# A change to a kernel

A Trainium2 kernel in raw Bass. Each change is traced through the code before it is run; then its result is given, and at the end why.

## The inputs

The reference program's inputs, by name, type and shape:

~~~text
L0_attn_x: float32 [1, 4096, 256]
L0_attn_W_kqv: float32 [256, 768]
L0_ffn_gate_weight: float32 [64, 256]
L0_ffn_e_bias: float32 [64]
L0_ffn_w1: float32 [64, 128, 256]
L0_ffn_w2: float32 [64, 256, 128]
L0_ffn_w3: float32 [64, 128, 256]
L0_ffn_shared_gate: float32 [256, 256]
L0_ffn_shared_up: float32 [256, 256]
L0_ffn_shared_down: float32 [256, 256]
L0_c: float32 [1, 256]
L0_wmod: float32 [256, 1536]
L1_attn_w_q: float32 [16, 16, 16]
L1_attn_w_k: float32 [16, 16, 16]
L1_attn_w_v: float32 [16, 16, 16]
L1_ffn_Wq: float32 [256, 512]
L1_ffn_Wk: float32 [256, 512]
L1_ffn_Wv: float32 [256, 512]
L1_ffn_Wqa: float32 [256, 64]
L1_ffn_Wqb: float32 [64, 512]
L1_ffn_Wka: float32 [256, 64]
L1_ffn_Wkb: float32 [64, 512]
L1_ffn_Wg1a: float32 [256, 16]
L1_ffn_Wg1b: float32 [16, 512]
L1_ffn_bg1: float32 [512]
L1_ffn_Wg2a: float32 [256, 16]
L1_ffn_Wg2b: float32 [16, 512]
L1_ffn_bg2: float32 [512]
L1_ffn_We: float32 [256, 4]
L1_ffn_Wga: float32 [256, 64]
L1_ffn_Wgb: float32 [64, 512]
L1_ffn_norm_w: float32 [64]
L1_ffn_Wo: float32 [512, 256]
L1_c: float32 [1, 256]
L1_wmod: float32 [256, 1536]
~~~

## The kernel

This version passes the check below. Parts that the changes do not touch are left out, as marked.

~~~python
from contextlib import ExitStack, contextmanager
import concourse.bass as bass
from concourse import mybir
P = 128
T = 4096
D = 256
KD = D // P
NT = T // P
CH = 512
NC = T // CH
TC = CH // P
LN_EPS = 1e-5
# ... lines 13 to 20 left out
SA, CA, GA, SB, CB, GB = range(6)
E = 64
# ... lines 23 to 25 left out
TOPK = 8
# ... lines 27 to 34 left out
def fresh_semaphores(nc, prefix):
    taken = []
    def sem(name):
        taken.append(nc.alloc_semaphore(prefix + name))
        return taken[-1]
    yield sem
    nc.clear_and_free_semaphores(taken)
    nc.all_engine_barrier()
def hold(eng, semaphore, value, passed):
    eng.wait_ge(semaphore, value)
    eng.sem_inc(passed, 1)
def modulation(nc, mod, ident, identb, c_in, w_in):
    with ExitStack() as ctx:
        sb = lambda n, s, d=F32: ctx.enter_context(nc.sbuf_tensor("mod_" + n, s, d))
        sem = ctx.enter_context(fresh_semaphores(nc, "mod_"))
# ... lines 50 to 59 left out
        ps = [[ctx.enter_context(nc.psum_tensor(f"ps_mod{l}{n}", [P, CH], F32)) for n in range(3)] for l in range(2)]
        c_loaded, w_loaded, c_exped, ones_set, id_clear, wide_ready, mod_summed, dve_step, ident_set = (
            sem(n) for n in ("c_loaded", "w_loaded", "c_exped", "ones_set", "id_clear", "wide_ready", "mod_summed",
                             "dve_step", "ident_set"))
        with nc.Block() as block:
# ... lines 65 to 79 left out
            def _(act):
                act.wait_ge(c_loaded, 32)
                act.activation(c_exp[:, :, :], c_col[:, :, :], ACT.Exp, scale=-1.0).then_inc(c_exped, 1)
            @block.vector
            def _(dve):
                n = [0]
                def link(ins):
                    n[0] += 1
                    ins.then_inc(dve_step, 1)
                    dve.wait_ge(dve_step, n[0])
# ... lines 90 to 133 left out
AUX = BIAS + 2 * NPR
LAID = AUX + NPART * HD0
KROWS = AUX + 3 * HD0
def norm_chunk(dve, step, passed, base, x, stats, aggr, rstd, h, scale, shift, order=lambda ap: ap, out=None):
    for j in range(TC):
        last = dve.bn_stats(stats[:, j, :], x[:, j, :])
# ... lines 140 to 142 left out
        last = dve.bn_aggr(aggr[:, j, :], stats[:, j, :])
    last.then_inc(step, 1)
    dve.wait_ge(step, base + 2)
    dve.tensor_scalar_add(rstd[:, :], aggr[:, :, 1], LN_EPS).then_inc(step, 1)
    dve.wait_ge(step, base + 4)
    dve.reciprocal(rstd[:, :], rstd[:, :]).then_inc(step, 1)
    dve.wait_ge(step, base + 5)
    for j in range(TC):
        last = dve.tensor_scalar(h[:, j, :], x[:, j, :], aggr[:, j, 0:1], rstd[:, j:j + 1], ALU.subtract, ALU.mult)
# ... lines 152 to 154 left out
    dve.tensor_tensor(h[:, :, :], h[:, :, :], wide(scale), ALU.mult).then_inc(step, 1)
    dve.wait_ge(step, base + 7)
    dve.tensor_tensor(h[:, :, :] if out is None else out, order(h[:, :, :]), order(wide(shift)),
                      ALU.add).then_inc(step, 1)
    dve.wait_ge(step, base + 8)
NORM_STEPS = 8
def sqrt_chunk(act, step, base, rstd):
    act.wait_ge(step, base + 3)
    act.activation(rstd[:, :], rstd[:, :], ACT.Sqrt).then_inc(step, 1)
# ... lines 164 to 171 left out
def project_heads(nc, xres, mod, ident, x_in, w_in, q_laid, k_laid, v_aug, k_aux, q_aux):
    with ExitStack() as ctx:
        sb = lambda n, s, d=F32: ctx.enter_context(nc.sbuf_tensor("proj_" + n, s, d))
        pb = lambda n, s, d=F32: ctx.enter_context(nc.psum_tensor("proj_" + n, s, d))
        sem = ctx.enter_context(fresh_semaphores(nc, "proj_"))
# ... lines 177 to 179 left out
        stats, aggr, rstd = sb("stats", [P, TC, 6]), sb("aggr", [P, TC, 2]), sb("rstd", [P, TC])
# ... lines 181 to 185 left out
        w_loaded, aux_set = sem("w_loaded"), sem("aux_set")
        x_loaded = [sem(f"x_loaded{i}") for i in range(2)]
        norm_step, hT_summed, hT_copied, dve_passed, sp_passed = (
            sem(n) for n in ("norm_step", "hT_summed", "hT_copied", "dve_passed", "sp_passed"))
        qk_summed, qk_high, qk_parts, v_set, v_summed, v_copied = (
            sem(n) for n in ("qk_summed", "qk_high", "qk_parts", "v_set", "v_summed", "v_copied"))
        parts_stored = [sem(f"parts_stored{b}") for b in range(4)]
        v_stored = [sem(f"v_stored{i}") for i in range(2)]
        NB = 4
        cols = [D, D + P, 0, P]
        with nc.Block() as block:
            @block.sync
            def _(sp):
                x_view = x_in.rearrange("a (n p) d -> p (a n) d", p=P)
                sp.dma_start(w[:, :, :], w_in.rearrange("(k p) n -> p k n", p=P)).then_inc(w_loaded, 16)
                with sp.Fori(0, NC // 2) as t:
                    for i in range(2):
                        sp.wait_ge(x_loaded[i], 16 * t)
                        tiles = bass.ds((2 * t + i) * TC, TC)
                        sp.dma_start(xres[:, tiles, :], x_view[:, tiles, :]).then_inc(x_loaded[i], 16)
                for laid, aux in ((k_laid, k_aux), (q_laid, q_aux)):
                    sp.dma_start(laid[:, 0:AUX, :], aux).then_inc(aux_set, 16)
                with sp.Fori(0, NC) as c:
                    for b in range(NB):
                        laid = q_laid if b < 2 else k_laid
                        hold(sp, qk_parts, NB * (c + 1) + b + 1, sp_passed)
                        for i in range(NPART):
                            rows = laid[b % 2 * (H0 // 2):(b % 2 + 1) * (H0 // 2), AUX + i * HD0:AUX + (i + 1) * HD0,
                                        bass.ds(c * CH, CH)]
                            sp.dma_start(rows, parts[b][:, i, :].bitcast(F32)).then_inc(parts_stored[b], 16)
# ... lines 216 to 226 left out
            def _(act):
# ... lines 228 to 232 left out
                def chunk(c, t, i, another):
                    for b in range(NB):
                        act.wait_ge(qk_summed, NB * c + b + 1)
                        act.wait_ge(parts_stored[b], 16 * NPART * c)
                        act.activation(parts[b][:, 0, :], psQ[b][:, :], ACT.Copy,
                                       scale=SCALE0 if b < 2 else 1.0).then_inc(qk_high, 1)
# ... lines 239 to 261 left out
            def _(dve):
                dve.sem_inc(qk_parts, NB)
# ... lines 264 to 268 left out
                def chunk(c, t, i, another):
                    for b in range(NB):
                        dve.wait_ge(qk_high, NB * c + b + 1)
                        dve.scalar_tensor_tensor(out=parts[b][:, 1, :], in0=psQ[b][:, :],
                                                 scalar=SCALE0 if b < 2 else 1.0, in1=parts[b][:, 0, :].bitcast(F32),
                                                 op0=ALU.mult, op1=ALU.subtract).then_inc(qk_parts, 1)
# ... lines 275 to 280 left out
            def _(pe):
                pe.sem_inc(hT_summed, KD)
                pe.sem_inc(v_summed, 2)
# ... lines 284 to 321 left out
class Chain:
    def __init__(self, eng, semaphore, base=0, passed=None, always=False):
        self.eng, self.semaphore, self.base, self.n, self.passed, self.always = eng, semaphore, base, 0, passed, always
    def __call__(self, ins, held=False):
        self.n += 1
        ins.then_inc(self.semaphore, 1)
        self.eng.wait_ge(self.semaphore, self.base + self.n)
        if self.passed is not None and (held or self.always):
            self.eng.sem_inc(self.passed, 1)
class Routing:
    def __init__(self, keep):
        sb = lambda n, s, d=F32: keep("route_" + n, s, d)
        ngt = TC * NGRP
        self.pay, self.tok = sb("pay", [P, TC, PAY]), sb("tok", [P, TC * D])
        self.o = [sb(f"o{g}", [P, CH]) for g in range(NG)]
        self.wr, self.bias = sb("wr", [P, KD, E]), sb("e_bias_wide", [P, E])
        self.rden, self.stats = sb("rden", [P, TC, H0]), sb("stats", [P, TC, 6])
        self.aggr, self.rstd = sb("aggr", [P, TC, 2]), sb("rstd", [P, TC])
        self.scores, self.biased = sb("scores", [P, TC, E]), sb("biased", [P, TC, E])
# ... lines 341 to 346 left out
        self.best, self.mask, self.maskb = sb("best", [P, TC, TOPK]), sb("mask", [P, TC, E]), sb("maskb", [P, TC, E], BF16)
        self.wsum, self.ranks = sb("wsum", [P, TC]), sb("ranks", [P, 2, TC, E])
        self.key8, self.none8 = sb("key8", [P, TC, TOPK]), sb("none8", [P, TC, TOPK])
        self.now = sb("now", [P, TC, TOPK], I32)
        self.taken, self.first_row, self.spare = sb("taken", [P, E]), sb("first_row", [P, E]), sb("spare", [P, 1])
        self.below = sb("below", [P, NGRP, NGRP])
        self.prior, self.onesb = sb("prior", [P, P], BF16), sb("onesb", [P, P], BF16)
        self.power, self.eps = sb("power", [P, TC]), sb("eps", [P, TC])
    def heads(self):
        return self.tok[:, :].rearrange("p (n d) -> p n d", n=TC)
    def turned(self):
        return self.tok[:, :].rearrange("p (k n) -> p k n", k=KD)
def every_tile(row):
    return row.unsqueeze(1).to_broadcast([P, TC, row.shape[-1]])
def divide_heads(dve, link, r, j, ps):
    heads = ps.rearrange("p (h w) -> p h w", h=H0)
    link(dve.reciprocal(r.rden[:, j, :], heads[:, :, HD0]))
    return dve.tensor_tensor(r.heads()[:, j, :].rearrange("p (h d) -> p h d", h=H0), heads[:, :, 0:HD0],
                             r.rden[:, j, :].unsqueeze(2).to_broadcast([P, H0, HD0]), ALU.mult)
def row_statistics(dve, link, r, x):
    for j in range(TC):
        last = dve.bn_stats(r.stats[:, j, :], x(j))
    link(last, held=True)
    for j in range(TC):
        last = dve.bn_aggr(r.aggr[:, j, :], r.stats[:, j, :])
    return last
# ... lines 373 to 383 stand in the diff
    (h0, l0), (h1, m1, l1) = (high[0], low[0]), (high[1], high[2], low[1])
    dve.tensor_tensor(h1[:, :, :], h0[:, :, 0:n], h0[:, :, n:2 * n], ALU.max)
    dve.tensor_tensor(m1[:, :, :], h0[:, :, 0:n], h0[:, :, n:2 * n], ALU.min)
    link(dve.tensor_tensor(l1[:, :, :], l0[:, :, 0:n], l0[:, :, n:2 * n], ALU.max))
    link(dve.tensor_tensor(l1[:, :, :], l1[:, :, :], m1[:, :, :], ALU.max))
def group_extremes(dve, link, r):
    link(dve.tensor_tensor(r.biased[:, :, :], r.scores[:, :, :], every_tile(r.bias[:, :]), ALU.add))
# ... lines 391 to 394 left out
def group_order(dve, link, r):
    pair_extremes(dve, link, r, (r.hi2, r.hi3, r.mid3), (r.lo2, r.lo3), 1)
    link(dve.tensor_tensor(r.gsum[:, :, :].rearrange("p n (g a) -> p (n g) a", a=1), r.hi3[:, :, :], r.lo3[:, :, :],
                           ALU.add))
    other = r.gsum[:, :, :].unsqueeze(2).to_broadcast([P, TC, NGRP, NGRP])
    own = r.gsum[:, :, :].unsqueeze(3).to_broadcast([P, TC, NGRP, NGRP])
    dve.tensor_tensor(r.ahead[:, :, :, :], other, own, ALU.is_gt)
    return dve.tensor_tensor(r.tied[:, :, :, :], other, own, ALU.is_equal)
def open_groups(eng, link, r):
    link(eng.tensor_tensor(r.tied[:, :, :, :], r.tied[:, :, :, :],
                           r.below[:, :, :].unsqueeze(1).to_broadcast([P, TC, NGRP, NGRP]), ALU.mult))
    link(eng.tensor_tensor(r.ahead[:, :, :, :], r.ahead[:, :, :, :], r.tied[:, :, :, :], ALU.add))
    for w in (4, 2):
        link(eng.tensor_tensor(r.ahead[:, :, :, 0:w], r.ahead[:, :, :, 0:w], r.ahead[:, :, :, w:2 * w], ALU.add))
    link(eng.tensor_tensor(r.rank[:, :, :], r.ahead[:, :, :, 0], r.ahead[:, :, :, 1], ALU.add))
    link(eng.tensor_scalar(r.rank[:, :, :], r.rank[:, :, :], float(TOPG), None, ALU.is_lt))
    return eng.tensor_tensor(r.open[:, :, :].rearrange("p n (g e) -> p n g e", g=NGRP),
                             r.biased[:, :, :].rearrange("p n (g e) -> p n g e", g=NGRP),
                             r.rank[:, :, :].unsqueeze(3).to_broadcast([P, TC, NGRP, GE]), ALU.mult)
def best_experts(dve, link, r):
    for n in range(TC):
        last = dve.max(out=r.best[:, n, :], in_=r.open[:, n, :])
    link(last, held=True)
    for n in range(TC):
        last = dve.match_replace(out=r.picked[:, n, :], in_to_replace=r.best[:, n, :], in_values=r.open[:, n, :],
                                 imm_value=TAKEN)
# ... lines 421 to 424 left out
def weight_sums(dve, link, r):
    link(dve.tensor_reduce(r.wsum[:, :], r.pay[:, :, D:D + E], AX, ALU.add))
    link(dve.tensor_scalar_add(r.wsum[:, :], r.wsum[:, :], 1e-20))
    return dve.reciprocal(r.wsum[:, :], r.wsum[:, :])
def weights_and_places(eng, link, r, ahead_here, in_tiles):
    weights = r.pay[:, :, D:D + E]
    base, pos, fits = r.biased, r.picked, r.open
    link(eng.tensor_scalar(r.wsum[:, :], r.wsum[:, :], ROUTE_SCALE, None, ALU.mult))
    eng.tensor_tensor(weights, weights, r.wsum[:, :].unsqueeze(2).to_broadcast([P, TC, E]), ALU.mult)
    link(eng.tensor_tensor(base[:, 1, :], in_tiles[:, 0, :], r.taken[:, :], ALU.add))
    eng.tensor_tensor(pos[:, 0, :], ahead_here[:, 0, :], r.taken[:, :], ALU.add)
    for n in range(2, TC):
        link(eng.tensor_tensor(base[:, n, :], in_tiles[:, n - 1, :], base[:, n - 1, :], ALU.add))
    eng.tensor_tensor(r.taken[:, :], in_tiles[:, TC - 1, :], base[:, TC - 1, :], ALU.add)
    link(eng.tensor_tensor(pos[:, 1:TC, :], ahead_here[:, 1:TC, :], base[:, 1:TC, :], ALU.add))
    link(eng.tensor_scalar(fits[:, :, :], pos[:, :, :], float(CAP), None, ALU.is_lt))
    eng.tensor_tensor(fits[:, :, :], fits[:, :, :], r.mask[:, :, :], ALU.mult)
    link(eng.tensor_tensor(pos[:, :, :], pos[:, :, :], every_tile(r.first_row[:, :]), ALU.add))
    return eng.tensor_tensor(pos[:, :, :], pos[:, :, :], fits[:, :, :], ALU.mult)
def chosen_slots(dve, link, r):
    for n in range(TC):
        last = dve.max(out=r.key8[:, n, :], in_=r.picked[:, n, :])
    link(last)
    link(dve.tensor_scalar(r.none8[:, :, :], r.key8[:, :, :], 0.0, None, ALU.is_equal))
    link(dve.scalar_tensor_tensor(out=r.key8[:, :, :], in0=r.none8[:, :, :], scalar=r.spare[:, 0:1],
                                  in1=r.key8[:, :, :], op0=ALU.mult, op1=ALU.add))
    return dve.tensor_scalar_add(r.now[:, :, :], r.key8[:, :, :], -1.0)
def send_rows(pool, r, x_rows, scattered):
    for n in range(TC):
        for k in range(TOPK):
            pool.indirect_dma_start(out=x_rows, out_offset=bass.IndirectOffsetOnAxis(
                ap=r.now[:, n, k:k + 1].bitcast(U32), axis=0), in_=r.pay[:, n, :], in_offset=None,
                bounds_check=SLOTS - 1, oob_is_err=False).then_inc(scattered, 16)
def routing_constants(pool, r, const_set):
# ... lines 459 to 469 left out
    pool.iota(r.first_row[:, :], pattern=[[CAP, E]], base=1, channel_multiplier=0,
              allow_small_or_imprecise_dtypes=True).then_inc(const_set, 1)
    pool.iota(r.spare[:, :], pattern=[[0, 1]], base=SLOTS + 1, channel_multiplier=1,
              allow_small_or_imprecise_dtypes=True).then_inc(const_set, 1)
ROUTE_CONSTANTS = 10
# ... lines 475 to 482 stand in the diff
def extras_ahead(g, u):
    return sum(1 for xg, xk in EXTRA if xg < g or xg == g and unit_at(xk) < u)
def unit_place(c, g, d, u):
    ahead = g + d - 1
    if isinstance(c, int) and NG * c + ahead < 0:
# ... lines 488 to 490 left out
    if isinstance(block, int) and block == 0:
        return place
    return place + len(EXTRA) * (block - 1) + extras_ahead(row, u)
def extra_place(c, i):
    g, k = EXTRA[i]
# ... lines 496 to 502 stand in the diff
        sb = lambda n, s, d=F32: ctx.enter_context(nc.sbuf_tensor("attn_" + n, s, d))
        pb = lambda n, s, d=F32: ctx.enter_context(nc.psum_tensor("attn_" + n, s, d))
        sem = ctx.enter_context(fresh_semaphores(nc, "attn_"))
        keys = [sb(f"keys{i}", [P, NPR, T], F32R) for i in range(2)]
        quer = [sb(f"quer{g}", [P, NPR, CH], F32R) for g in range(NG)]
# ... lines 508 to 516 left out
        k_loaded = [[sem(f"k_loaded{i}{b}") for b in range(4)] for i in range(2)]
        q_loaded = [sem(f"q_loaded{g}") for g in range(NG)]
        v_loaded = [sem(f"v_loaded{b}") for b in range(4)]
        unit_summed, unit_read, max_ready, high_ready, low_ready, rows_turned, rows_stored, rows_loaded = (
            sem(n) for n in ("unit_summed", "unit_read", "max_ready", "high_ready", "low_ready", "rows_turned",
                             "rows_stored", "rows_loaded"))
# ... lines 523 to 532 stand in the diff
        with nc.Block() as block:
            @block.sync
            def _(sp):
                def load_keys(g, b):
                    i, n = g % 2, slice(b * QUART * P, (b + 1) * QUART * P)
# ... lines 538 to 543 left out
                def load_queries(c, g):
                    n = bass.ds(c * CH, CH)
# ... lines 546 to 555 left out
                def set_rows(s, g):
                    hold(sp, rows_turned, s + 1, sp_passed)
                    sp.dma_start(m_rows.rearrange("(ct b i) -> b ct i", b=4, i=P // 4),
                                 mturned[:, :]).then_inc(rows_stored, 16)
                    hold(sp, rows_stored, 16 * (s + 1), sp_passed)
                    for h in range(2):
                        rows = m_rows.rearrange("(h r q) -> h r q", h=2, q=CH)[h]
                        at = slice(h * HALF + BIAS, h * HALF + AUX)
                        sp.dma_start(quer[g][at, :, :].bitcast(F32),
                                     rows.unsqueeze(1).to_broadcast([AUX - BIAS, NPR, CH])).then_inc(rows_loaded, 16)
                def step(c, g, last):
                    s = NG * c + g
                    for b in range(4):
# ... lines 569 to 573 left out
                        if not (last and g == NG - 1):
                            hold(sp, pv_done, 2 * (NT * s + (b + 1) * QUART + 2), sp_passed)
                            load_vals((g + 1) % NG, b)
                    if not last:
                        hold(sp, score_ready, EXPS * (s + 1), sp_passed)
# ... lines 579 to 597 left out
            def _(pool):
# ... lines 599 to 604 left out
                for b in range(SLOTS // step_rows):
                    pool.wait_ge(unit_read, 2 + UNITS + 16 * (b + 1))
                    pool.dma_start(x_rows[b * step_rows:(b + 1) * step_rows, :].rearrange("(p r) d -> p r d", p=P),
                                   zeros[:, :].unsqueeze(1).to_broadcast([P, CLEAR_ROWS, PAY])).then_inc(cleared, 16)
                pool.dma_start(y_rows[SLOTS:SLOTS + SPARE, :], zeros[:, 0:D]).then_inc(cleared, 16)
                pool.wait_ge(cleared, 16 * (SLOTS // step_rows + 1))
# ... lines 611 to 635 stand in the diff
                    hold(pool, scattered, SENT * c, pool_passed)
                    assert link.n == POOL_LINKS, link.n
                with pool.Fori(1, NC) as c:
                    route(c)
            @block.scalar
            def _(act):
# ... lines 642 to 650 left out
                def router_exp(c):
                    act.wait_ge(unit_read, read(c, LOGITS))
                    act.activation(r.scores[:, :, :], r.scores[:, :, :], ACT.Exp, scale=-1.0).then_inc(r_exped, 1)
                def step(c, g, first):
                    s = NG * c + g
                    exps(s, g, 0)
                    if not (first and g == 0):
                        if not first and g == 1:
                            act.wait_ge(unit_summed, summed(c, HEADS + 1))
# ... lines 660 to 671 left out
            def _(dve):
                high, low = (mrows[:, :].rearrange("p (c i t) -> p c i t", c=HG, i=BIAS)[:, :, i, :] for i in range(BIAS))
                combos = mmax[:, :].rearrange("p (c t) -> p c t", c=HG)
                def maxima(s, i, place):
                    dve.wait_ge(unit_read, place + 3)
# ... lines 677 to 681 left out
                def low_part(s):
                    dve.wait_ge(high_ready, s + 1)
                    dve.scalar_tensor_tensor(out=low, in0=combos, scalar=-1.0, in1=high.bitcast(F32), op0=ALU.mult,
                                             op1=ALU.subtract).then_inc(low_ready, 1)
                def turn(s, first):
                    dve.wait_ge(low_ready, s + 1)
                    if not first:
                        dve.wait_ge(rows_stored, 16 * s)
                    dve.transpose(mturned[:, :], mrows[:, :].bitcast(F32)).then_inc(rows_turned, 1)
                def heads(c, i, link):
                    dve.wait_ge(unit_summed, summed(c, HEADS + i))
# ... lines 693 to 700 stand in the diff
                    dve.tensor_copy(r.turned()[:, k, :], ps_max[extra_buffer(TURN + k)][:, 0, :]).then_inc(unit_read, 1)
                def logits(c):
                    dve.wait_ge(unit_summed, summed(c, LOGITS))
                    dve.tensor_copy(r.scores[:, :, :].rearrange("p n e -> p (n e)"),
                                    ps_max[extra_buffer(LOGITS)][:, 0, 0:TC * E]).then_inc(unit_read, 1)
                def sigmoid(c, link):
                    dve.wait_ge(r_exped, c)
                    link(dve.tensor_scalar_add(r.scores[:, :, :], r.scores[:, :, :], 1.0))
                    link(dve.reciprocal(r.scores[:, :, :], r.scores[:, :, :]))
# ... lines 710 to 718 stand in the diff
                def ranks(c, link):
                    dve.wait_ge(unit_summed, summed(c, RANKS))
# ... lines 721 to 730 stand in the diff
                        i = [(xg, unit_at(xk)) for xg, xk in EXTRA].index((g, u))
                        if i < TURN:
                            heads(c, i, link)
                        elif i < LOGITS:
                            copy_h(c, i - TURN)
                        elif i == LOGITS:
# ... lines 737 to 745 stand in the diff
                    s = NG * c + g + d
                    i = (g + d) % 2
                    for u in range(UNITS):
                        kb, row = divmod(u, TC * NPR)
                        tile, pair = divmod(row, NPR)
# ... lines 751 to 753 left out
                        dve.tensor_reduce(mpart[i][:, kb, TC * pair + tile::TC * NPR], ps_max[buffer][:, :, :], AX,
                                          ALU.max).then_inc(unit_read, 1)
# ... lines 756 to 769 left out
                def chunk(c, steps=NG):
                    link = Chain(dve, dve_step, DVE_LINKS * (c - 1), dve_passed)
                    for g in range(steps):
                        units(c, g, 1, link=link)
                    assert link.n == DVE_LINKS, link.n
# ... lines 775 to 782 left out
            def _(pe):
                pe.sem_inc(unit_read, 2)
                pe.sem_inc(pv_done, 4)
                pe.sem_inc(exp_done, 2)
                def unit_half(c, g, d, u, h):
# ... lines 788 to 796 left out
                    pe.wait_ge(unit_read, place + 1)
# ... lines 798 to 826 left out
                def extra(c, i):
                    ps = ps_max[extra_buffer(i)]
                    pe.wait_ge(unit_read, extra_place(c, i) + 1)
# ... lines 830 to 835 left out
                    elif i < LOGITS:
                        k = i - TURN
                        pe.wait_ge(pay_set, c)
                        for j in range(TC):
                            mm = pe.transpose(ps[:, 0, j * P:(j + 1) * P], r.pay[:, j, k * P:(k + 1) * P], ident[:, :])
                    elif i == LOGITS:
                        pe.wait_ge(unit_read, read(c, TURN + 1))
# ... lines 843 to 846 left out
                    else:
                        pe.wait_ge(mask_set, c)
# ... lines 849 to 906 left out
def shared_expert(nc, xres, mod, ident, hT_rows, x_rows, r, slots, w_gate, w_up, w_down):
    with ExitStack() as ctx:
        sb = lambda n, s, d=F32: ctx.enter_context(nc.sbuf_tensor("disp_" + n, s, d))
        pb = lambda n, s, d=F32: ctx.enter_context(nc.psum_tensor("disp_" + n, s, d))
        sem = ctx.enter_context(fresh_semaphores(nc, "disp_"))
# ... lines 912 to 921 left out
        h_loaded = [sem(f"h_loaded{i}") for i in range(HB)]
        (w_loaded, o_turned, o_read, dve_step, pool_step, x_added, stats_set, rstd_set, pay_set, h_turned, h_copied,
         r_summed, r_exped, mask_set, rank_summed, weighted, slots_set, scattered, gu_summed, gated, act_done, down_summed,
         down_read, shared_added) = (
            sem(n) for n in ("w_loaded o_turned o_read dve_step pool_step x_added stats_set rstd_set pay_set h_turned "
# ... lines 927 to 930 left out
        with nc.Block() as block:
# ... lines 932 to 944 left out
            def _(pool):
                link = Chain(pool, pool_step)
                pool.wait_ge(stats_set, 1)
                inverse_deviation(pool, link, r).then_inc(rstd_set, 1)
                pool.wait_ge(slots_set, 1)
                link(pool.tensor_copy(slots[:, last_rows, :], r.now[:, :, :]))
                send_rows(pool, r, x_rows, scattered)
                pool.wait_ge(scattered, SENT)
            @block.scalar
            def _(act):
# ... lines 955 to 964 left out
                act.activation(r.scores[:, :, :].rearrange("p n e -> p (n e)"), psR[:, 0:TC * E], ACT.Exp,
                               scale=-1.0).then_inc(r_exped, 1)
# ... lines 967 to 969 left out
            def _(dve):
# ... lines 971 to 977 left out
                def add_shared(c):
                    for m in range(2):
                        rows = xres[:, c * TC + 2 * m:c * TC + 2 * m + 2, :]
# ... lines 981 to 985 left out
                        dve.tensor_tensor(rows, rows, part[m][:, :, :], ALU.add).then_inc(shared_added, 1)
# ... lines 987 to 993 left out
                row_statistics(dve, link, r, xrow).then_inc(stats_set, 1)
                dve.wait_ge(rstd_set, 1)
                normalised_rows(dve, link, r, xrow, mod).then_inc(pay_set, 1)
                multiply(0)
                dve.wait_ge(r_exped, 1)
# ... lines 999 to 1004 left out
                expert_mask(dve, r).then_inc(mask_set, 1)
                dve.wait_ge(mask_set, 1)
# ... lines 1007 to 1012 left out
                chosen_slots(dve, link, r).then_inc(slots_set, 1)
# ... lines 1014 to 1020 left out
            def _(pe):
# ... lines 1022 to 1050 left out
                pe.wait_ge(pay_set, 1)
# ... lines 1052 to 1063 left out
                pe.wait_ge(mask_set, 1)
# ... lines 1065 to 1071 left out
def experts(nc, ident, x_rows, y_rows, w13, w2t):
    with ExitStack() as ctx:
        sb = lambda n, s, d=F32: ctx.enter_context(nc.sbuf_tensor("exp_" + n, s, d))
        pb = lambda n, s, d=F32: ctx.enter_context(nc.psum_tensor("exp_" + n, s, d))
        sem = ctx.enter_context(fresh_semaphores(nc, "exp_"))
# ... lines 1077 to 1089 left out
        w13_loaded, w2_loaded, x_loaded, y_stored = (
            [sem(f"{n}{i}") for i in range(2)] for n in ("w13_loaded", "w2_loaded", "x_loaded", "y_stored"))
        (sp_passed, dve_passed, xT_summed, xT_copied, h_summed, gated, h_done, y_summed, y_copied, w_picked) = (
            sem(n) for n in ("sp_passed", "dve_passed", "xT_summed", "xT_copied", "h_summed", "gated", "h_done",
# ... lines 1094 to 1108 left out
        with nc.Block() as block:
            @block.sync
            def _(sp):
                def load_w13(e, i):
                    sp.dma_start(w1w3[i][:, :, :, :].rearrange("p m k f -> p (m k f)"),
                                 w13[bass.ds(e, 1)].rearrange("a p n -> p (a n)")).then_inc(w13_loaded[i], 16)
                def load_w2(e, i):
                    sp.dma_start(w2[i][:, :], w2t[bass.ds(e, 1)].rearrange("a f h -> f (a h)")).then_inc(w2_loaded[i], 16)
# ... lines 1117 to 1149 left out
                for i in range(2):
                    sp.wait_ge(y_stored[i], 16 * E // 2)
# ... lines 1152 to 1165 left out
            def _(dve):
                dve.sem_inc(y_copied, CT)
                def pick(e, t, i):
# ... lines 1169 to 1178 left out
                def scale(e, t, i):
                    dve.wait_ge(w_picked, e + 1)
                    dve.wait_ge(y_stored[i], 16 * t)
                    dve.wait_ge(y_summed, CT * (e + 1))
                    for c in range(CT):
                        dve.tensor_scalar(y[i][:, c, :], psY[i][:, c, :], wrow[i][:, c:c + 1], None,
                                          ALU.mult).then_inc(y_copied, 1)
# ... lines 1186 to 1229 left out
BLK = CH
AHEAD1 = TC + 2
def rope_attention(nc, xres, slots, y_rows, mod_before, mod, ident, w_blocks, cos_t, sin_t):
    with ExitStack() as ctx:
        sb = lambda n, s, d=F32: ctx.enter_context(nc.sbuf_tensor("ra_" + n, s, d))
        pb = lambda n, s, d=F32: ctx.enter_context(nc.psum_tensor("ra_" + n, s, d))
        sem = ctx.enter_context(fresh_semaphores(nc, "ra_"))
# ... lines 1237 to 1240 left out
        rows, total = ([sb(f"{n}{i}", s) for i in range(2)] for n, s in (("rows", [P, TOPK, D]), ("total", [P, D])))
# ... lines 1242 to 1244 left out
        stats, aggr, rstd = sb("stats", [P, TC, 6]), sb("aggr", [P, TC, 2]), sb("rstd", [P, TC])
        row = [sb(f"row{i}", [P, T]) for i in range(2)]
        mask = sb("mask", [P, BLK + (TC - 1) * P])
# ... lines 1248 to 1256 left out
        w_loaded, t_loaded = sem("w_loaded"), sem("t_loaded")
        gathered = [sem(f"gathered{i}") for i in range(2)]
        (rows_read, sum_step, norm_step, hT_summed, hT_copied, ab_summed, ab_read, rot_step, v_summed, v_copied) = (
            sem(n) for n in ("rows_read", "sum_step", "norm_step", "hT_summed", "hT_copied", "ab_summed", "ab_read",
                             "rot_step", "v_summed", "v_copied"))
        (mask_step, s_summed, s_copied, s_masked, top_ready, exped, t_turned, t_copied, o_summed, o_read, step) = (
            sem(n) for n in ("mask_step", "s_summed", "s_copied", "s_masked", "top_ready", "exped", "t_turned",
# ... lines 1264 to 1266 left out
        before = lambda s: sum(blocks(n) for n in range(s))
        plain = lambda s: before(s) - s
        following = lambda s: s // TC + 1 if s // TC + 1 < NC else None
        with nc.Block() as block:
# ... lines 1271 to 1279 left out
            def _(pool):
                pool.memset(mask[:, :], 0.0).then_inc(mask_step, 1)
# ... lines 1282 to 1294 left out
            def _(pe):
# ... lines 1296 to 1302 left out
                def heads(c, n):
                    b, x = n % KD, n // KD
                    if n == 0:
                        pe.wait_ge(hT_copied, KD * (c + 1))
                    else:
                        pe.wait_ge(ab_read, NAB * c + n)
                    pe.matmul(psR[0][:, :], w[:, 2 * x, b, :], hT[:, b, :], start=True, stop=True)
                    pe.matmul(psR[1][:, :], w[:, 2 * x + 1, b, :], hT[:, b, :], start=True, stop=True).then_inc(ab_summed, 1)
# ... lines 1311 to 1319 left out
                def scores(s):
# ... lines 1321 to 1387 left out
            def _(act):
# ... lines 1389 to 1406 left out
                def exps(s):
# ... lines 1408 to 1411 left out
                    act.activation(row[s % 2][:, 0:width], row[s % 2][:, 0:width], ACT.Exp, bias=top[s % 2][:, 0:1],
                                   scale=SCALE1, accum_out=den[s % 2][:, 0:1]).then_inc(exped, 1)
# ... lines 1414 to 1431 left out
            def _(dve):
                link = Chain(dve, step)
                summing = Chain(dve, sum_step)
                def sum_rows(n):
                    dve.wait_ge(gathered[n % 2], 16 * TOPK * (n // 2 + 1))
                    dve.tensor_reduce(total[n % 2][:, :], rows[n % 2][:, :, :].rearrange("p k d -> p d k"), AX,
                                      ALU.add).then_inc(rows_read, 1)
# ... lines 1439 to 1441 left out
                def statistics(c):
# ... lines 1443 to 1451 left out
                    dve.tensor_scalar_add(rstd[:, :], aggr[:, :, 1], LN_EPS).then_inc(norm_step, 1)
                def normalise(c):
# ... lines 1454 to 1459 left out
                    dve.reciprocal(rstd[:, :], rstd[:, :]).then_inc(norm_step, 1)
# ... lines 1461 to 1466 left out
                    dve.tensor_tensor(h, h, wide(mod[:, CA, :]), ALU.mult).then_inc(norm_step, 1)
                    dve.wait_ge(norm_step, base + 7)
                    dve.wait_ge(hT_summed, KD * c)
                    dve.tensor_tensor(h_head[:, :, :].rearrange("p n (h q) -> p n q h", h=H1), by_head(h),
                                      by_head(wide(mod[:, SA, :])), ALU.add).then_inc(norm_step, 1)
                def rotate(c, n):
# ... lines 1473 to 1481 left out
                    dve.tensor_tensor(out, out, turned[:, n % 2, :], ALU.add).then_inc(rot_step, 1)
                def maximum(s):
# ... lines 1484 to 1493 left out
                    dve.tensor_tensor(last, psS[(before(s) + nb - 1) % 2][:, :], mask[:, at:at + BLK],
                                      ALU.add).then_inc(s_masked, 1)
# ... lines 1496 to 1565 left out
DK = 64
KDV = HL * DK
NE = 4
GC = P // 2
# ... lines 1570 to 1576 left out
def low_rank(nc, xres, mod, ident, hT_d, low_d, m2_d, emT_d, emask, erw, tri, cen, w_low, w_e):
    with ExitStack() as ctx:
        sb = lambda n, s, d=F32: ctx.enter_context(nc.sbuf_tensor("low_" + n, s, d))
        pb = lambda n, s, d=F32: ctx.enter_context(nc.psum_tensor("low_" + n, s, d))
        sem = ctx.enter_context(fresh_semaphores(nc, "low_"))
# ... lines 1582 to 1585 left out
        stats, aggr, rstd = sb("stats", [P, TC, 6]), sb("aggr", [P, TC, 2]), sb("rstd", [P, TC])
# ... lines 1587 to 1730 left out
def linear_attention(nc, xres, mod, ident, hT_d, low_d, m2_d, emT_d, emask, erw, tri, cen, w_qkv, w_up, biases, norm_w, w_o, out):
    with ExitStack() as ctx:
        sb = lambda n, s, d=F32: ctx.enter_context(nc.sbuf_tensor("gla_" + n, s, d))
        pb = lambda n, s, d=F32: ctx.enter_context(nc.psum_tensor("gla_" + n, s, d))
        sem = ctx.enter_context(fresh_semaphores(nc, "gla_"))
# ... lines 1736 to 1760 left out
        sq, on = sb("sq", [P, HL, DK]), sb("on", [P, HL, DK])
# ... lines 1762 to 1798 left out
        with nc.Block() as block:
# ... lines 1800 to 2091 left out
            def _(pe):
# ... lines 2093 to 2142 left out
                def scores(tile, kind):
# ... lines 2144 to 2163 left out
                def decay_sums(tile):
# ... lines 2165 to 2167 left out
                    for b in range(NPAIR):
                        for odd in range(2):
                            rows, head = slice(odd * DK, odd * DK + DK), slice((2 * b + odd) * DK, (2 * b + odd + 1) * DK)
                            pe.matmul(pdec[rows, b, 0, :], ls[i][:, 0, head], halves[:, :], start=True, stop=True)
                    for b in range(NPAIR):
                        for odd in range(2):
                            rows, head = slice(odd * DK, odd * DK + DK), slice((2 * b + odd) * DK, (2 * b + odd + 1) * DK)
# ... lines 2175 to 2177 left out
                def keys_values(tile):
# ... lines 2179 to 2181 left out
                    for b in range(NPAIR):
                        for e in range(NS):
                            for odd in range(2):
                                head, rows = slice((2 * b + odd) * DK, (2 * b + odd + 1) * DK), slice(odd * DK, odd * DK + DK)
# ... lines 2186 to 2188 left out
                def intra(tile):
# ... lines 2190 to 2193 left out
                    for hh in range(HL):
                        for a in (a1, a2):
                            for late in range(2):
                                rows = slice(late * GC, late * GC + GC)
# ... lines 2198 to 2235 left out
def program(nc, x, w_kqv, c0, wmod0, w_router, e_bias, w_gate, w_up, w_down, w13, w2t, c1, wmod1, w_rope, cos_t,
            sin_t, w_low, w_experts, w_qkv, w_lora_up, b_g1, b_g2, norm_w, w_o, k_aux, q_aux, out):
    dram = lambda name, shape, dt=F32: nc.dram_tensor(name, shape, dt).ap()
    with ExitStack() as whole:
        keep = lambda ctx, n, s, d=F32: ctx.enter_context(nc.sbuf_tensor(n, s, d))
        mod = [keep(whole, f"mod{l}", [P, 6, D]) for l in range(2)]
        ident, identb = keep(whole, "ident", [P, P]), keep(whole, "identb", [P, P], BF16)
        xres = keep(whole, "xres", [P, NT, D])
# ... lines 2244 to 2308 left out
~~~

## The check

Each version is built for the chip and then run in the instruction-level simulator with its race detector on. The run must end, and the outputs must be finite and agree with the reference within bounds. A version can fail by a data race, a semaphore race, a deadlock, NaN or inf, wrong values, a read of memory that it has not written, or a refusal by the build. The simulator fills memory that was never written with NaN and refuses most reads of bytes that still belong to an earlier tile.

## Change 1, to the kernel above

~~~diff
--- before.py
+++ after.py
@@ -373,11 +373,13 @@
 def inverse_deviation(pool, link, r):
     link(pool.tensor_tensor(r.rstd[:, :], r.aggr[:, :, 1], r.eps[:, :], ALU.add))
     return pool.tensor_tensor(r.rstd[:, :], r.rstd[:, :], r.power[:, :], ALU.pow)
+def centred_rows(eng, r, x):
+    for j in range(TC):
+        last = eng.tensor_scalar(r.pay[:, j, 0:D], x(j), r.aggr[:, j, 0:1], r.rstd[:, j:j + 1], ALU.subtract, ALU.mult)
+    return last
 def normalised_rows(eng, link, r, x, mod):
     h = r.pay[:, :, 0:D]
-    for j in range(TC):
-        last = eng.tensor_scalar(r.pay[:, j, 0:D], x(j), r.aggr[:, j, 0:1], r.rstd[:, j:j + 1], ALU.subtract, ALU.mult)
-    link(last)
+    link(centred_rows(eng, r, x))
     link(eng.tensor_tensor(h, h, every_tile(mod[:, CB, :]), ALU.mult))
     return eng.tensor_tensor(h, h, every_tile(mod[:, SB, :]), ALU.add)
 def pair_extremes(dve, link, r, high, low, n):
@@ -475,8 +477,9 @@
 EXTRA = ((0, 4), (0, 6), (0, 20), (0, 22), (1, 6), (2, 6))
 HEADS, TURN, LOGITS, RANKS = 0, 2, 4, 5
 EXP_TILE = 9
-STATS_AT, SIGMOID_AT, EXTREMES_AT, ORDER_AT, PICK_AT, MASK_AT, WSUM_AT, SLOTS_AT = (
-    (0, 13), (1, 11), (1, 13), (1, 14), (1, 22), (1, 23), (2, 7), (2, 16))
+ADD_AT, STATS_AT, CENTRE_AT, SCALE_AT, SHIFT_AT, SIGMOID_AT, EXTREMES_AT, ORDER_AT = (
+    (0, 8), (0, 10), (0, 13), (0, 14), (0, 15), (1, 11), (1, 13), (1, 14))
+OPEN_AT, PICK_AT, MASK_AT, WSUM_AT, PLACE_AT, SLOTS_AT = (1, 16), (1, 18), (1, 19), (1, 20), (2, 8), (2, 10)
 assert len(EXTRA) % 2 == 0
 def unit_at(k):
     return AHEAD + 2 * k + 1
@@ -496,7 +499,7 @@
     return UNITS * (NG * c + g + 1) + unit_at(k) + 1 + len(EXTRA) * (c - 1) + i
 def extra_buffer(i):
     return (unit_at(EXTRA[i][1]) + 1 + i) % 2
-DVE_LINKS, POOL_LINKS = 21, 19
+DVE_LINKS, POOL_LINKS = 43, 2
 SENT = 16 * TC * TOPK
 def bias_attention(nc, q_laid, k_laid, m_rows, v_aug, x_rows, y_rows, hT_rows, xres, mod, ident, r, slots, w_router, e_bias):
     with ExitStack() as ctx:
@@ -523,10 +526,10 @@
         score_ready, exp_done, pv_done, o_copied, sp_passed, pool_passed, dve_passed = (
             sem(n) for n in ("score_ready", "exp_done", "pv_done", "o_copied", "sp_passed", "pool_passed", "dve_passed"))
         zeros_set, cleared, w_loaded, const_set = (sem(n) for n in ("zeros_set", "cleared", "w_loaded", "const_set"))
-        (dve_step, pool_step, x_added, stats_set, pay_set, h_stored, r_exped, scored, opened, mask_set, weighted, wsum_set,
-         pos_set, slots_set, scattered) = (
-            sem(n) for n in ("dve_step pool_step x_added stats_set pay_set h_stored r_exped scored opened mask_set "
-                             "weighted wsum_set pos_set slots_set scattered").split())
+        (dve_step, pool_step, stats_set, rstd_set, pay_set, h_stored, r_exped, mask_set, slots_set,
+         scattered) = (
+            sem(n) for n in ("dve_step pool_step stats_set rstd_set pay_set h_stored r_exped mask_set slots_set "
+                             "scattered").split())
         LK, LQ, LR = 4 * 16, 4 * 16, 2 * 16
         summed = lambda c, i: extra_place(c, i) + 1
         read = lambda c, i: extra_place(c, i) + 3
@@ -611,25 +614,11 @@
                 pool.wait_ge(w_loaded, 32)
                 def route(c):
                     link = Chain(pool, pool_step, POOL_LINKS * (c - 1), pool_passed, always=True)
-                    rows = xres[:, bass.ds((c - 1) * TC, TC), :]
-                    hold(pool, unit_read, read(c, HEADS + 1), pool_passed)
-                    link(pool.tensor_tensor(r.heads(), r.heads(), every_tile(mod[:, GA, :]), ALU.mult))
-                    pool.tensor_tensor(r.heads(), rows, r.heads(), ALU.add).then_inc(x_added, 1)
-                    hold(pool, x_added, c, pool_passed)
-                    pool.tensor_copy(rows, r.heads())
                     hold(pool, stats_set, c, pool_passed)
-                    link(inverse_deviation(pool, link, r))
-                    normalised_rows(pool, link, r, lambda j: r.heads()[:, j, :], mod).then_inc(pay_set, 1)
+                    inverse_deviation(pool, link, r).then_inc(rstd_set, 1)
                     hold(pool, unit_read, read(c, TURN + 1), pool_passed)
                     pool.dma_start(hT_rows[:, :, bass.ds((c - 1) * CH, CH)], r.turned()).then_inc(h_stored, 16)
                     hold(pool, h_stored, 16 * c, pool_passed)
-                    hold(pool, scored, c, pool_passed)
-                    open_groups(pool, link, r).then_inc(opened, 1)
-                    hold(pool, mask_set, c, pool_passed)
-                    pool.tensor_tensor(r.pay[:, :, D:D + E], r.scores[:, :, :], r.mask[:, :, :],
-                                       ALU.mult).then_inc(weighted, 1)
-                    hold(pool, wsum_set, c, pool_passed)
-                    weights_and_places(pool, link, r, r.ranks[:, 0, :, :], r.ranks[:, 1, :, :]).then_inc(pos_set, 1)
                     hold(pool, slots_set, c, pool_passed)
                     link(pool.tensor_copy(slots[:, bass.ds((c - 1) * TC, TC), :], r.now[:, :, :]))
                     send_rows(pool, r, x_rows, scattered)
@@ -693,8 +682,24 @@
                     for half_ in range(2):
                         last = divide_heads(dve, link, r, 2 * i + half_, ps_max[extra_buffer(HEADS + i)][:, half_, :])
                     last.then_inc(unit_read, 1)
+                def add_heads(c, link):
+                    rows = xres[:, bass.ds((c - 1) * TC, TC), :]
+                    dve.wait_ge(unit_read, read(c, HEADS + 1))
+                    link(dve.tensor_tensor(r.heads(), r.heads(), every_tile(mod[:, GA, :]), ALU.mult))
+                    link(dve.tensor_tensor(r.heads(), rows, r.heads(), ALU.add))
+                    dve.tensor_copy(rows, r.heads())
+                def centre(c, link):
+                    dve.wait_ge(rstd_set, c)
+                    link(centred_rows(dve, r, lambda j: r.heads()[:, j, :]))
+                def scale(c, link):
+                    h = r.pay[:, :, 0:D]
+                    link(dve.tensor_tensor(h, h, every_tile(mod[:, CB, :]), ALU.mult))
+                def shift(c, link):
+                    h = r.pay[:, :, 0:D]
+                    dve.tensor_tensor(h, h, every_tile(mod[:, SB, :]), ALU.add).then_inc(pay_set, 1)
                 def statistics(c, link):
-                    hold(dve, x_added, c, dve_passed)
+                    dve.wait_ge(dve_step, DVE_LINKS * (c - 1) + link.n)
+                    dve.sem_inc(dve_passed, 1)
                     row_statistics(dve, link, r, lambda j: r.heads()[:, j, :]).then_inc(stats_set, 1)
                 def copy_h(c, k):
                     dve.wait_ge(unit_summed, summed(c, TURN + k))
@@ -710,9 +715,10 @@
                 def extremes(c, link):
                     group_extremes(dve, link, r)
                 def order(c, link):
-                    group_order(dve, link, r).then_inc(scored, 1)
+                    link(group_order(dve, link, r))
+                def open_(c, link):
+                    link(open_groups(dve, link, r), held=True)
                 def pick(c, link):
-                    hold(dve, opened, c, dve_passed)
                     best_experts(dve, link, r)
                 def mask(c, link):
                     expert_mask(dve, r).then_inc(mask_set, 1)
@@ -721,10 +727,13 @@
                     dve.tensor_copy(r.ranks[:, :, :, :].rearrange("p a n e -> p (a n e)"),
                                     ps_max[extra_buffer(RANKS)][:, 0, :]).then_inc(unit_read, 1)
                 def sums(c, link):
-                    dve.wait_ge(weighted, c)
-                    weight_sums(dve, link, r).then_inc(wsum_set, 1)
+                    dve.wait_ge(mask_set, c)
+                    link(dve.tensor_tensor(r.pay[:, :, D:D + E], r.scores[:, :, :], r.mask[:, :, :], ALU.mult))
+                    link(weight_sums(dve, link, r))
+                def places(c, link):
+                    dve.wait_ge(unit_read, read(c, RANKS))
+                    link(weights_and_places(dve, link, r, r.ranks[:, 0, :, :], r.ranks[:, 1, :, :]), held=True)
                 def set_slots(c, link):
-                    hold(dve, pos_set, c, dve_passed)
                     chosen_slots(dve, link, r).then_inc(slots_set, 1)
                 def pieces(c, g, u, link):
                     if (g, u) in (((xg, unit_at(xk))) for xg, xk in EXTRA):
@@ -737,9 +746,11 @@
                             logits(c)
                         else:
                             ranks(c, link)
-                    for (at_g, at_k), piece in ((STATS_AT, statistics), (SIGMOID_AT, sigmoid), (EXTREMES_AT, extremes),
-                                                (ORDER_AT, order), (PICK_AT, pick), (MASK_AT, mask), (WSUM_AT, sums),
-                                                (SLOTS_AT, set_slots)):
+                    for (at_g, at_k), piece in ((ADD_AT, add_heads), (STATS_AT, statistics), (CENTRE_AT, centre),
+                                                (SCALE_AT, scale), (SHIFT_AT, shift), (SIGMOID_AT, sigmoid),
+                                                (EXTREMES_AT, extremes), (ORDER_AT, order), (OPEN_AT, open_),
+                                                (PICK_AT, pick), (MASK_AT, mask), (WSUM_AT, sums),
+                                                (PLACE_AT, places), (SLOTS_AT, set_slots)):
                         if (g, u) == (at_g, unit_at(at_k)):
                             piece(c, link)
                 def units(c, g, d, behind=True, first=False, link=None):
~~~

### Trace

1. The diff, hunk by hunk.
 - `centred_rows` is split out of `normalised_rows`, with the same `r.pay`, `r.aggr` and `r.rstd` accesses.
 - The placement table changes: `ADD_AT`, `CENTRE_AT`, `SCALE_AT`, `SHIFT_AT`, `OPEN_AT` and `PLACE_AT` are new, and others move.
 - `DVE_LINKS` goes from 21 to 43 and `POOL_LINKS` from 19 to 2.
 - Semaphores `x_added, scored, opened, weighted, wsum_set, pos_set` go and `rstd_set` comes.
 - Pool's `route` keeps the deviation, the `hT_rows` store, the `slots` copy and the scatter.
 - The vector engine gains `add_heads`, `centre`, `scale`, `shift` (tok, xres, pay), `open_`, the weight product and `places`.
 - `pieces` lists the new pieces.

2. Do the link asserts hold? The old Pool count is heads 1, deviation 2 (inner and outer), normalise 2, `open_groups` 6, `weights_and_places` 7 (1+1+2+1+1+1), copy 1, which makes 19. The new count is one inner deviation link and one copy, which makes 2. For the vector engine the old value is 21. Added: `add_heads` 2, `centre` 1, `scale` 1, `order` 1, `open_` 6+1, `sums` 2, `places` 7+1, which is 22 in all. 21+22 is 43, so both asserts hold.

3. Does a piece wait on something issued after it? `add_heads` at (0,8) waits for `read(c, HEADS + 1)`, and that extra is at (0,6). `places` at (2,8) waits for RANKS at (2,6). `sums` at (1,20) follows `mask` at (1,19). `centre` at (0,13) waits `rstd_set` ≥ c, which Pool raises after `stats_set` from (0,10). `pay_set` comes at (0,15), before PE's TURN at (0,20). `SIGMOID_AT`, `EXTREMES_AT` and `ORDER_AT` keep their places. Pool at chunk c needs `stats_set`, then TURN's reads, then `slots_set`, in the order in which they arrive. No cycle appears.

4. Same-engine reads after writes. The Trainium skill's Vector engine page says the pipeline drain does not make a same-engine read-after-write safe. `add_heads` links the multiply and the add before `tensor_copy(rows, r.heads())`. `statistics` starts after those links, and its own wait on `DVE_LINKS * (c - 1) + link.n` names a count already reached (6 for c = 1: heads 4, add 2). `centre` and `scale` are linked before `shift`. `order` is now linked before `open_` reads `tied` and `ahead`. In `weights_and_places` each dependent read follows a link: `fits` times mask follows the `is_lt` link, and the last product follows the `first_row` link, which also covers the mask product. The new outer links cover `wsum`, `open` and `picked`. Nothing unordered shows here.

5. Who wrote the constants that now have a vector reader? `r.below` and `r.first_row` were read by Pool before. `routing_constants` raises `const_set`; the line of Pool's wait on it is left out. The vector engine reaches `open_` only after `rstd_set` ≥ 1, which follows Pool's setup in program order, so a Pool wait before `route` would carry over. This stays without a finding.

6. `r.pay`, `r.now`, `r.aggr` and `r.rstd` over two chunks. `send_rows` for c reads `pay` and `now`, and Pool holds on `scattered` 16·TC·TOPK·c before going on to chunk c+1. `centre(c+1)` waits `rstd_set` ≥ c+1, raised after that hold, so `pay` closes. `now` is written still later, at (2,10). `aggr` for c+1 is written after the vector engine waited `rstd_set` ≥ c. Pool rewrites `rstd` only after `stats_set` c+1, which follows `centre(c)`. All close through `rstd_set` or `stats_set`.

7. `r.tok` has two views: `heads()` and `turned()` are the same bytes. Within chunk c the vector engine writes the heads at (0,4) and (0,6) and reads them in `add_heads`, `statistics` and `centre`. `copy_h` then overwrites them at (0,20) and (0,22). All of these are on one in-order queue with links between, so they close. The outside reader is the Pool DMA `pool.dma_start(hT_rows[...], r.turned()).then_inc(h_stored, 16)`.

8. What orders that DMA read for c before the next write of tok? The next write is `divide_heads` in `heads(c+1, 0)`, the `tensor_tensor` into `r.heads()`. Take c = 1. Pool waits `read(1, TURN + 1)`, issues the DMA and holds `h_stored` ≥ 16. Before the change Pool then ran `open_groups(...).then_inc(opened, 1)`, and the vector engine's `pick` had `hold(dve, opened, c, dve_passed)`. Thus `h_stored` 16 → Pool → `opened` 1 → vector engine → heads of chunk 2. `pos_set` was a second such edge.

9. After the change, Pool's outputs following the `h_stored` hold are `pool_step` (the slots copy), `pool_passed` and `scattered`, then `rstd_set` for chunk 2. `rstd_set` 1 was raised before the DMA was issued, so it says nothing of it. `rstd_set` 2 is waited at `centre(2)`, at (0,13), after heads(2) has written tok at (0,4) and (0,6). Worse, Pool cannot raise it before `stats_set` 2, which itself follows those writes.

10. Is there another edge? `heads(c, i)` prints in full across the plain lines and the hunk context: it waits only `unit_summed`, whose producer is PE. `extra` on PE waits `unit_read`, raised by the vector engine; its HEADS branch is partly left out, as is part of the vector engine's `units`. No printed wait names `h_stored` outside Pool. `pool_passed` per chunk falls from 29 (19 links and 10 holds) to 7 (2 and 5), and no printed line waits on it. `slots_set` runs from the vector engine to Pool, the wrong way.

11. Could time alone cover it? The DMA starts near (0,22) of one chunk and the overwrite comes steps later, so the values would normally be right. The DMA page of the Trainium skill gives the completion semaphore as the ordering a kernel author has. Here only Pool waits on it, and nothing printed carries it to the vector engine. By the printed lines the DMA read and the write of tok are unordered from chunk 2 on.

12. Remaining places. `xres` rows are now written by the vector engine. Each is read in `add_heads` before the copy overwrites it, with a link between. The quadrants of the two SBUF inputs all start at partition 0. The five `dve_passed` increments per chunk (statistics, `row_statistics`, `open_`, `best_experts`, `places`) match the five of the old code.

13. Weighing: counts, links and constants raise no finding. The one fault is the removed Pool-to-vector edge `opened`/`pos_set`, which also protected tok from the `hT_rows` store. Finite and likely correct values are expected, but a detector of unordered accesses should report the DMA's read of `r.turned()` against the next chunk's head write. The doubt lies in the omitted PE and vector lines. The forecast is a data race.

Verdict before the run: it fails with a data race (chance of passing: 25 in 100).

### Result

The version failed with a data race.

~~~text
RaceCondition: Single-core race (core 0)
WRITE(route_tok) without proper synchronization with prior op READ(route_tok) that updates attn_h_stored to 16, but this WRITE only waited on attn_h_stored >= 0. The prior op is SDMA packets on SWDGE queue 0 (qPoolDynamic) engines 0,1,2,3,4,5,6,7,8,9,10,11,12,13,14,15 (#19 on engine 0).
Prior Instruction I-1654 :  PL DMACopy out=[dt.float32@hT_rows_set:R[Pool_tmp_1652][[4096, 256], [1, 1], [1, 512]], R64[Pool_bcreg1_lo:Pool_bcreg1_hi]] in=[dt.float32@route_tok_set:[[1024, 128], [512, 2], [1, 512]], R64[Pool_bcreg1_lo:Pool_bcreg1_hi]] queue=qPoolDynamic mode=Copy oob_is_err=True cce_op=AluOpType.bypass single_packet=False ant_dge_precooked=False  update:S[attn_h_stored]+=16
Current Instruction I-6622 : DVE TensorTensor wait:S[attn_dve_step]>=R[DVE_tmp_6619] out=[dt.float32@route_tok_set:[[1024, 128], [1, 256]]] in=[dt.float32@attn_ps_max0_set:[[1024, 128], [32, 16], [1, 16]], dt.float32@route_rden_set:[[64, 128], [1, 16], [0, 16]]] op=AluOpType.mult 
~~~

## Trying a fix

Steps 8 to 11 found this. The prior READ is the store from `r.turned()` that raises `attn_h_stored`. The WRITE is the `tensor_tensor` in `divide_heads`, which waited only on `attn_dve_step`. `heads` must wait for the preceding chunk's count, 16 * (c - 1), before its first write to `route_tok`.

~~~diff
--- before.py
+++ after.py
@@ -679,4 +679,5 @@
                     dve.transpose(mturned[:, :], mrows[:, :].bitcast(F32)).then_inc(rows_turned, 1)
                 def heads(c, i, link):
+                    dve.wait_ge(h_stored, 16 * (c - 1))
                     dve.wait_ge(unit_summed, summed(c, HEADS + i))
                     for half_ in range(2):
~~~

The wait stands before the reciprocal whose link precedes the first write, so every write of the heads follows the earlier store. For c = 1 the count is 0. Pool raises the awaited count without needing anything of chunk c, so no cycle arises, and its own hold orders the next increment after the counted ones. No link count changes. The remaining risk is another lost Pool edge in the left-out lines, hidden so far by this race. Chance of passing: 85 in 100.

The patched version passed the check.

The patched version passed with only this wait added, which bears out that the missing order was the fault; it was not run on a chip. The patch cures the fault. It keeps the whole change and gives up only running the heads ahead of an unfinished store. The wait for the second `i` repeats one already met.

## Why change 1 failed

The deciding rule is the DMA page of the Trainium skill: the ordering available to a kernel author is the completion semaphore. Before the change Pool's `opened`, `weighted` and `pos_set`, all raised after its hold on `h_stored`, carried that order to the vector engine. On a chip too nothing orders the pair; data would be damaged only if the DMA is still reading about a chunk later, which is not run.

The trace in hindsight. The forecast before the change was right. Steps 7 to 9 decided it. Recounted: 19 old and 2 new Pool links, 22 links added to 21 for the vector engine, `pool_passed` 29 down to 7, `dve_passed` 5 and 5 in the printed lines.

One statement in step 10 is not exact: `heads` does not wait only on `unit_summed`, because `divide_heads` also waits on `dve_step` through `link`. That is the vector engine's own count and carries nothing from Pool, so the conclusion of step 10 stands. Step 8 is incomplete: it names `opened` and `pos_set` but omits `weighted`, a third edge of the same kind. Step 7 names the Pool DMA as the outside reader of tok, but PE's LOGITS branch also waits for the turned copies and the lines of its reads are left out; the vector engine's `logits` waits for that extra before the next heads, so the finding stands.

Steps 5 and 10 rested partly on left-out lines (`const_set`, PE's HEADS branch, parts of `units`). The message's `>= 0` settles the doubt of step 10. It does not settle the doubt of step 5, but the patched version has the same vector reads of those constants and passed. The trace named no second fault, and the run of the patched version showed none.

To carry over. When work moves off an engine that also issues a DMA and waits for it, list every semaphore that engine raised after that wait. Check that some wait still orders the DMA's read before the next writer of its source, and its write before the next access of its destination, under every view of those bytes.
